# A change to a kernel

A Trainium2 kernel in raw Bass. Each change is traced through the code before it is run; then its result is given, and at the end why.

## The inputs

From the reference program:

~~~python
kernel_name = 'mk_xattn_ffn_d1_seqx_r8_51f745'
~~~

The reference program's inputs, by name, type and shape:

~~~text
x: float32 [8, 128, 512]
ctx_4096: float32 [8, 128, 512]
L0_xattn_Wq: float32 [512, 4096]
L0_xattn_bq: float32 [4096]
L0_xattn_Wkv: float32 [512, 2048]
L0_xattn_bkv: float32 [2048]
L0_xattn_Wo: float32 [4096, 512]
L0_xattn_bo: float32 [512]
L0_ffn_W_base: float32 [512, 512]
L0_ffn_b_base: float32 [512]
L0_ffn_lora_A: float32 [16, 8, 512]
L0_ffn_lora_B: float32 [16, 512, 8]
L0_ffn_router_W: float32 [16, 512]
L0_ffn_router_b: float32 [16]
L0_ffn_domain_prior: float32 [16]
L0_ffn_active: int32 [4]
~~~

## The kernel

This version passes the check below. Parts that the changes do not touch are left out, as marked.

~~~python
from contextlib import ExitStack
import concourse.bass as bass
from concourse import mybir
F32 = mybir.dt.float32
F32R = mybir.dt.float32r
I32 = mybir.dt.int32
ALU = mybir.AluOpType
ACT = mybir.ActivationFunctionType
AX_X = mybir.AxisListType.X
P = 128
B = 8
HID = 512
C = HID // P
G = 8
H = 4
UNITS = G * B
HALF = B // 2 * P
E_TOT, E_ACT, RANK = 16, 4, 8
ER, JR = E_TOT * RANK, E_ACT * RANK
STACK = 3 * JR
BIAS_ROWS = slice(STACK, STACK + 2)
SCALE = float(P) ** -0.5
EPS = 1e-5
# ... lines 24 to 39 stand in the diff
NEXT_ORDER = [("a", 1), ("a", 2), ("b", 1), ("b", 2), ("a", 6), ("b", 6), ("a", 7), ("b", 7),
# ... lines 41 to 44 left out
ORDER = [FIRST_ORDER] + [NEXT_ORDER] * (G - 1)
# ... lines 46 to 50 left out
RING = 7
BLK = P // 4
VALUE_SLOTS = {-4: 0} | {B * g + 4: g + 1 for g in range(G - 1)}
BO_SLOTS = [1, 2, 3, 4, 5, 6, 9, 10]
PAIR = {"a": 0, "b": 1}
SUM_X = (1, 6, 7, 4)
# ... lines 57 to 59 left out
SUM_BLOCK = {5: 0, 6: 1, 7: 2, 3: 3}
# ... lines 61 to 67 left out
def build(nc, x, ctx_t, wq, wk, wv, wo, bq, bk, bv, bo, w_base, b_base, lora_a, lora_b,
          router_w, router_b, prior, active, out):
    stack = ExitStack()
    with stack:
        def sb(name, shape, dt=F32, within=stack):
            return within.enter_context(nc.sbuf_tensor(name, shape, dt))
        def ps(name, shape):
# ... lines 75 to 80 stand in the diff
        wq_hi = sb("wq_hi", [P, RING, 2, P], F32R)
        wq_lo = sb("wq_lo", [P, RING, 2, P], F32R)
        ident = sb("ident", [P, P])
        bias_q = sb("bias_q", [P, G * H])
        bias_k = sb("bias_k", [P, G])
# ... lines 86 to 114 left out
            ctx_raw = sb("ctx_raw", [P, B, C, P], within=early)
        raw_q = sb("raw_q", [P, H, C, P])
        sum_q = sb("sum_q", [P, 2, 4, 2, P])
        with ExitStack() as first:
            ctx_hi = sb("ctx_hi", [P, C, B * P], F32R, first)
            ctx_lo = sb("ctx_lo", [P, C, B * P], F32R, first)
            wk_hi = sb("wk_hi", [P, 2, C, P], F32R, first)
            wk_lo = sb("wk_lo", [P, 2, C, P], F32R, first)
            raw_k = sb("raw_k", [P, 2, C, P], within=first)
            kst = sb("kst", [P, 2, HALF], within=first)
# ... lines 125 to 135 stand in the diff
        ot_lo = sb("ot_lo", [P, 2, H * P], F32R)
        q_two_odd = sb("q_two_odd", [P, H, HALF])
# ... lines 138 to 172 left out
        v_kept = nc.dram_tensor("v_kept", (G, P, B, P), F32, kind="Internal").ap()
# ... lines 174 to 178 left out
        out_ps = ps("out_ps", [P, HID])
        qx_ps = ps("qx_ps", [P, 2, HALF])
# ... lines 181 to 194 stand in the diff
        out_stored = sem("out_stored")
# ... lines 196 to 210 stand in the diff
        sum_step, wq_hi_done, wq_lo_done = sem("sum_step"), sem("wq_hi_done"), sem("wq_lo_done")
        q_done, qx_stored, qy_stored = sem("q_done"), sem("qx_stored"), sem("qy_stored")
        scored, maxed, exped, inverted, normed = (sem(n) for n in (
# ... lines 214 to 222 left out
        x2t_stored, x2hi_stored, x2lo_stored = sem("x2t_stored"), sem("x2hi_stored"), sem("x2lo_stored")
        wb_hi_done, wb_lo_done = sem("wb_hi_done"), sem("wb_lo_done")
        lora_in_done, gate_step, gate_exped = sem("lora_in_done"), sem("gate_step"), sem("gate_exped")
# ... lines 226 to 236 stand in the diff
            return 16 * [k_buffer(m) for m in range(jobs)].count(i)
# ... lines 238 to 262 left out
        def za_ps(b):
            return qx_ps[0:STACK, 1, P:2 * P] if b < 4 else score_ps[0:STACK, 0, 0:P]
        def projects_first(u):
            return u <= LAST + 1 and len(slot_products(u)) < 2
        def by_head(raw):
# ... lines 268 to 274 stand in the diff
        LAST = UNITS - B
        BASE_PARTS = {LAST - 2: (0, 1), LAST - 1: (2, 3)}
        @block.sync
        def _(sp):
# ... lines 279 to 286 stand in the diff
                sp.dma_start(raw_k[:, g % 2, :, :], wk[g, :, :, :]).then_inc(rawk_in[g % 2], 16)
# ... lines 288 to 300 stand in the diff
            def load_q(g, h):
                if g:
                    sp.wait_ge(wq_lo_done, NQ * (g - 1) + 1 + ORDER[g - 1].index(("a" if h < 2 else "b", 4)))
                    sp.wait_ge(sum_step, 8 * (g - 1) + (4 if h < 2 else 8))
                sp.dma_start(raw_q[:, h, :, :], wq[H * g + h, :, :, :]).then_inc(rawq_in[h], 16)
            def load_o(g, h):
                if g:
                    sp.wait_ge(wo_lo_done, H * (g - 1) + h + 1)
# ... lines 309 to 321 stand in the diff
            def swap_x(i):
                sp.wait_ge(x_turned, 4 * i + 4)
                for a in range(H):
                    rows = slice(a * BLK, (a + 1) * BLK)
                    sp.dma_start(x_kept[i, :, a, :].rearrange("(c j) x -> j c x", c=H),
# ... lines 327 to 335 stand in the diff
                sp.wait_ge(turned, t + 1)
                for a in range(H):
                    rows = slice(a * BLK, (a + 1) * BLK)
                    sp.dma_start(kept[:, a, :].rearrange("(c j) x -> j c x", c=H),
                                 turned_32[rows, :, :, :].rearrange("j c h i -> j c (h i)")).then_inc(pt_out, 16)
                if t >= 2:
                    sp.wait_ge(ptlo_stored, t - 1)
                sp.wait_ge(pt_out, 16 * H * (t + 1))
# ... lines 344 to 399 stand in the diff
                    load_values(g + 1)
                if w == 1 and 0 <= g < G - 1:
# ... lines 402 to 421 left out
                if u == LAST - 4:
                    sp.wait_ge(wq_lo_done, NQ * G)
                    sp.dma_start(base_all[BIAS_ROWS, :], b_base.to_broadcast([2, HID])).then_inc(base_in, 16)
                    sp.dma_start(wb_raw, w_base.rearrange("c p n -> p c n")).then_inc(wb_in, 16)
# ... lines 426 to 432 stand in the diff
                    sp.dma_start(lb_raw, lora_b).then_inc(ffn_in, 16)
# ... lines 434 to 438 left out
        def _(pool):
# ... lines 440 to 447 left out
            def minus(dst, a, b):
                return nc.gpsimd.tensor_tensor(dst, a, b, ALU.subtract)
            def ctx_low(b):
                pool.wait_ge(ctx_hi_done, b + 1)
                cols = slice(b * P, (b + 1) * P)
                minus(ctx_lo[:, :, cols], ctx_raw[:, b, :, :], ctx_hi[:, :, cols].bitcast(F32)).then_inc(ctx_lo_late, 1)
# ... lines 454 to 462 stand in the diff
                pool.wait_ge(y_added, b + 1)
                nc.gpsimd.tensor_tensor(y[:, b, :], y[:, b, :], bo_all[:, :], ALU.add).then_inc(bo_added, 1)
            def power(first, count, seen):
                var = mean_rstd[:, first:first + count, 1]
                pool.wait_ge(eps_added, seen)
                nc.gpsimd.tensor_tensor(var, var, minus_half[:, 0:count], ALU.pow).then_inc(rstd_done, 1)
            def x_low(i):
                cols = slice(i * P, (i + 1) * P)
                pool.wait_ge(xhi_stored, 3 * i + 1)
                for k in range(2):
                    ins = minus(blocks_of(xn_lo[:, k, :, cols]), xt[2 * i][:, 2 * k:2 * k + 2, :, :],
                                blocks_of(xn_hi[:, k, :, cols].bitcast(F32)))
                ins.then_inc(xlo_stored, 1)
# ... lines 476 to 483 stand in the diff
                s = [sum_q[:, i, k, :, :] for k in range(4)]
# ... lines 485 to 495 left out
            def low_q(n):
                g, i = divmod(n, NQ)
                pair, prod = ORDER[g][i]
                pool.wait_ge(wq_hi_done, n + 1)
                if prod in RAW_BLOCK:
                    h, c = RAW_BLOCK[prod]
                    src = raw_q[:, 2 * PAIR[pair] + h, c:c + 2, :]
                else:
                    src = sum_q[:, PAIR[pair], SUM_BLOCK[prod], :, :]
                minus(wq_lo[:, n % RING, :, :], src, wq_hi[:, n % RING, :, :].bitcast(F32)).then_inc(wq_lo_done, 1)
            def low_o(g, h):
# ... lines 507 to 534 stand in the diff
                pool.wait_ge(x2hi_stored, b + 1)
                minus(x2_lo[b % 2], x2_t, x2_hi[b % 2].bitcast(F32)).then_inc(x2lo_stored, 1)
# ... lines 537 to 573 left out
        def _(act):
            def copy(dst, src):
                return nc.scalar.activation(dst, src, ACT.Copy)
# ... lines 577 to 604 stand in the diff
                    act.wait_ge(attended, B * (g - 1))
                copy(v_hi[g % 2][:, :, :], v_lo[g % 2][:, :, :].bitcast(F32)).then_inc(v_hi_done, 1)
# ... lines 607 to 612 stand in the diff
                copy(blocks_of(xn_hi[:, 2, :, cols]), xt[2 * i + 1][:, 2:4, :, :]).then_inc(xhi_stored, 1)
            def split_sums(i):
                act.wait_ge(xt_summed, 4 * i + 4)
                copy(xn_hi[:, 3:7, :, i * P:(i + 1) * P], xt_sum[:, :, :, :]).then_inc(xhi_stored, 1)
            def high_q(n):
# ... lines 618 to 661 left out
            def store_pt(t):
# ... lines 663 to 665 left out
                copy(heads(pt_hi[:, :]), by_head(pt_raw[:, t % 2, :, :, :])).then_inc(pthi_stored, 1)
            def store_ot(t):
                act.wait_ge(attended, t + 1)
# ... lines 669 to 714 stand in the diff
# ... lines 715 to 717 left out
                src = qx_ps[:, 0, :].rearrange("p (c n) -> p c n", c=C)
# ... lines 719 to 731 left out
            for u in ALL_SLOTS:
# ... lines 733 to 754 left out
                for g_, i in slot_products(u):
# ... lines 756 to 762 stand in the diff
                    act.wait_ge(az_done, 2)
                    copy(az[:, :, :], qx_ps[:, 1, 0:C * (JR + E_ACT)].rearrange("p (c n) -> p c n", c=C)).then_inc(az_stored, 1)
# ... lines 765 to 786 left out
# ... lines 787 to 793 stand in the diff
# ... lines 794 to 821 left out
            def minus(dst, a, b):
                return nc.vector.tensor_tensor(dst, a, b, ALU.subtract)
            def ctx_low(b):
# ... lines 825 to 833 stand in the diff
                for i in range(count):
                    dve.wait_ge(stats_done, seen + i + 1)
                    nc.vector.bn_aggr(mean_rstd[:, first + i, :], stats[:, first + i, :]).then_inc(aggr_done, 1)
                var = mean_rstd[:, first:first + count, 1]
# ... lines 838 to 852 left out
            def first_norm(j):
                if j:
                    dve.wait_ge(x_turned, j)
                row_norm(norm_x, j, ROWS[j], j // 2 + 1)
                dve.wait_ge(rows_normed, j + 1)
                if j >= 4:
                    dve.wait_ge(x_out, 16 * H)
                nc.vector.transpose(x_32[:, :, j % 4, :, :].rearrange("p c k i -> p k c i"),
                                    norm_x.rearrange("p (k c j) -> p k c j", k=C, c=C)).then_inc(x_turned, 1)
            def x_sums(i):
                one, two = xt[2 * i:2 * i + 2]
# ... lines 864 to 876 stand in the diff
# ... lines 877 to 906 left out
            def store_qy(g, i):
# ... lines 908 to 915 left out
                if prod == 2 and g:
                    dve.wait_ge(scored, B * (g - 1) + 4)
# ... lines 918 to 939 stand in the diff
            def gate_logits(b):
                dve.wait_ge(lora_in_done, b + 1)
                nc.vector.tensor_tensor(gates[:, 0, :], qx_ps[:, 1, JR:JR + E_ACT], gate_bias[:, :],
# ... lines 943 to 1024 left out
        def _(pe):
            def three(dst, terms, start=True, stop=True, onto=False):
                n = len(terms)
                for i, (s_hi, s_lo, m_hi, m_lo) in enumerate(terms):
                    nc.tensor.matmul(dst, s_hi, m_hi, start=start and i == 0, stop=False, skip_group_check=onto)
# ... lines 1030 to 1056 stand in the diff
                ins.then_inc(rows_turned, 1)
            def product(g, i):
                pair, prod = ORDER[g][i]
# ... lines 1060 to 1096 left out
            def project(u):
# ... lines 1098 to 1101 left out
                for h in range(H):
# ... lines 1103 to 1106 left out
                    for i, (s, m) in enumerate(((ot_hi, hi), (ot_hi, lo), (ot_lo, hi))):
                        ins = nc.tensor.matmul(out_ps[:, :], s[:, par, cols], m,
                                               start=(h == 0 and i == 0), stop=(h == H - 1 and i == 2))
                    ins.then_inc(projected, 1)
# ... lines 1111 to 1125 stand in the diff
                if b:
# ... lines 1127 to 1181 left out
            for u in ALL_SLOTS:
# ... lines 1183 to 1190 left out
                if mix is not None:
# ... lines 1192 to 1195 left out
                    if u >= UNITS:
# ... lines 1197 to 1204 stand in the diff
# ... lines 1205 to 1224 left out
    def by_head(w, width):
        return w.reshape(C, P, -1, width).transpose(2, 1, 0, 3)
# ... lines 1227 to 1256 left out
~~~

## The check

Each version is built for the chip and then run in the instruction-level simulator with its race detector on. The run must end, and the outputs must be finite and agree with the reference within bounds. A version can fail by a data race, a semaphore race, a deadlock, NaN or inf, wrong values, a read of memory that it has not written, or a refusal by the build. The simulator fills memory that was never written with NaN and refuses most reads of bytes that still belong to an earlier tile.

## Change 1, to the kernel above

~~~diff
--- before.py
+++ after.py
@@ -24,16 +24,18 @@
 PRIOR_EPS = 1e-12
 LORA_SCALING = 16.0 / 8.0
 WARM_UP = 8
-JOBS = ([("v", b) for b in range(B)] + [("k", n) for n in range(4)]
-        + [job for n in range(B) for job in (("v", B + n), ("k", 4 + n))] + [("k", n) for n in range(12, 16)])
-JOB_AT = {job: n for n, job in enumerate(JOBS)}
-EARLY_JOBS = 28
-JOB_BANK = [n % 4 for n in range(EARLY_JOBS)] + [2, 3, 2, 3]
-LATE_JOBS = {-3: (28, 29), -2: (30, 31)}
+V_ORDER = [1, 2, 6, 7, 4, 5, 3]
+V_PAIRS = B // 2
+V_DONE = len(V_ORDER) * V_PAIRS
+CTX_SUMS = [6, 7, 5, 3]
+K_ORDER = [(0, 0), (1, 0), (0, 1), (1, 1)] + [(g, half) for g in range(2, G) for half in range(2)]
+K_LAST = [K_ORDER.index((g, 1)) for g in range(G)]
+K_BANK = [0, 1] + [m % 4 for m in range(10)] + [2, 3, 2, 3]
+EARLY_K = 12
+LATE_JOBS = {-3: (12, 13), -2: (14, 15)}
+HIGH_K = {K_LAST[g - 2]: g for g in range(2, G)}
 ROWS = [0, 4, 1, 5, 2, 6, 3, 7]
-NORMS = {9: (4, 5), 11: (6, 7)}
-SPLITS = {11: 0, 14: 1, 18: 2, 21: 3}
-SWAPS, READS = {7: 0, 13: 1}, {9: 0, 17: 1}
+SPLITS = {2: 0, 3: 1, 5: 2, 6: 3}
 FIRST_ORDER = [("a", 1), ("b", 1), ("a", 2), ("b", 2), ("a", 6), ("b", 6), ("a", 7), ("b", 7),
                ("a", 4), ("b", 4), ("a", 5), ("b", 5), ("a", 3), ("b", 3)]
 FIRST_SLOTS = [-8, -8, -7, -7, -6, -6, -5, -5, -4, -4, -4, -2, -1, -1]
@@ -75,6 +77,14 @@
             return stack.enter_context(nc.psum_tensor(name, shape, F32))
         def sem(name):
             return stack.enter_context(nc.semaphore(name))
+        with ExitStack() as values:
+            raw_v = sb("raw_v", [P, C, 2, HID], within=values)
+            one_ctx = sb("one_ctx", [P, 2, HALF], within=values)
+            two_wv = sb("two_wv", [P, 2, HID], within=values)
+            sc_hi = sb("sc_hi", [P, 2, 2, HALF], F32R, values)
+            sc_lo = sb("sc_lo", [P, 2, 2, HALF], F32R, values)
+            v_right = sb("v_right", [P, V_PAIRS, HID], within=values)
+            v_lower = sb("v_lower", [P, V_PAIRS, HID], within=values)
         xn_hi = sb("xn_hi", [P, 7, 2, HALF], F32R)
         xn_lo = sb("xn_lo", [P, 7, 2, HALF], F32R)
         y = sb("y", [P, B, HID])
@@ -125,11 +135,14 @@
             x_32 = sb("x_32", [P, C, 4, C, BLK], within=first)
             xt_raw = sb("xt_raw", [P, C, 4, C, BLK], within=first)
             xt_sum = sb("xt_sum", [P, 4, 2, P], within=first)
-            raw_v = sb("raw_v", [P, C, HID], within=first)
-            wv_hi = sb("wv_hi", [P, C, HID], F32R, first)
-            wv_lo = sb("wv_lo", [P, C, HID], F32R, first)
+            spare = sb("spare", [P, 4 * HID], within=first)
+            wv_hi = sb("wv_hi", [P, 2, 2, HID], F32R, first)
+            wv_lo = sb("wv_lo", [P, 2, 2, HID], F32R, first)
             vst = sb("vst", [P, 3, HID], within=first)
             kst_third = sb("kst_third", [P, HALF], within=first)
+        two_ctx = spare[:, 0:2 * HALF].rearrange("p (c n) -> p c n", c=2)
+        three_ctx = spare[:, 2 * HALF:4 * HALF].rearrange("p (c n) -> p c n", c=2)
+        xt_next = spare[:, :].rearrange("p (a r k i) -> p a r k i", a=H, r=H, k=H)
         wo_hi = sb("wo_hi", [P, H, HID], F32R)
         wo_lo = sb("wo_lo", [P, H, HID], F32R)
         ot_hi = sb("ot_hi", [P, 2, H * P], F32R)
@@ -181,14 +194,17 @@
         qy_ps = ps("qy_ps", [P, 2, HALF])
         k_buffers = [kst[:, 0, :], kst[:, 1, :], kst_third[:, :]]
         job_ps = [score_ps[:, 0, :], score_ps[:, 1, :], att_ps[:, :], out_ps[:, :]]
+        vx_ps = [qx_ps[:, 0, :], qx_ps[:, 1, :], qy_ps[:, 0, :], qy_ps[:, 1, :]]
+        bias_in = sem("bias_in")
         small_in, ffn_in, bo_in, base_in, wb_in = (sem(n) for n in ("small_in", "ffn_in", "bo_in", "base_in", "wb_in"))
         ctx_in = [sem(f"ctx_in{b}") for b in range(B)]
         x_in = [sem(f"x_in{j}") for j in range(B)]
-        rawv_in = [sem(f"rawv_in{c}") for c in range(C)]
+        rawv_in, rawv_more = [sem(f"rawv_in{c}") for c in range(C)], [sem(f"rawv_more{i}") for i in range(2)]
         rawk_in = [sem(f"rawk_in{i}") for i in range(2)]
         rawq_in = [sem(f"rawq_in{h}") for h in range(H)]
         rawo_in = [sem(f"rawo_in{h}") for h in range(H)]
-        v_spilled = [sem(f"v_spilled{i}") for i in range(3)]
+        v_spilled, sum_spilled = [sem(f"v_spilled{i}") for i in range(3)], sem("sum_spilled")
+        first_spilled = sem("first_spilled")
         k_spilled = [sem(f"k_spilled{i}") for i in range(3)]
         k_in = [sem(f"k_in{i}") for i in range(2)]
         v_in = [sem(f"v_in{i}") for i in range(2)]
@@ -196,15 +212,18 @@
         const_done, ident_done, sel_step, bias_done = (sem(n) for n in (
             "const_done", "ident_done", "sel_step", "bias_done"))
         ctx_hi_done, ctx_lo_early, ctx_lo_late = sem("ctx_hi_done"), sem("ctx_lo_early"), sem("ctx_lo_late")
-        wv_hi_done, wv_lo_first, wv_lo_second = sem("wv_hi_done"), sem("wv_lo_first"), sem("wv_lo_second")
+        wv_hi_done, wv_lo_done, sc_hi_done, sc_lo_done = (sem(n) for n in (
+            "wv_hi_done", "wv_lo_done", "sc_hi_done", "sc_lo_done"))
+        ctx_step, wv_step = sem("ctx_step"), sem("wv_step")
+        vx_stored, vy_stored = sem("vx_stored"), sem("vy_stored")
         wk_hi_done, wk_lo_done = sem("wk_hi_done"), sem("wk_lo_done")
         v_done, k_done = sem("v_done"), sem("k_done")
-        v_stored, k_stored = sem("v_stored"), sem("k_stored")
+        k_stored = sem("k_stored")
         stats_done, aggr_done, eps_added, rstd_done, rows_normed = (sem(n) for n in (
             "stats_done", "aggr_done", "eps_added", "rstd_done", "rows_normed"))
         rows_turned, xt_summed, x_turned = sem("rows_turned"), sem("xt_summed"), sem("x_turned")
         x_out, xt_in = sem("x_out"), sem("xt_in")
-        xhi_stored, xlo_stored = sem("xhi_stored"), sem("xlo_stored")
+        xhi_stored, xlo_stored, xlo_sums = sem("xhi_stored"), sem("xlo_stored"), sem("xlo_sums")
         prior_picked, prior_logged, gate_bias_done = (sem(n) for n in (
             "prior_picked", "prior_logged", "gate_bias_done"))
         bo_added = sem("bo_added")
@@ -226,11 +245,17 @@
         za_turned, za_hi, zat_stored = sem("za_turned"), sem("za_hi"), sem("zat_stored")
         ffn_done, out_added = sem("ffn_done"), sem("out_added")
         block = stack.enter_context(nc.Block())
-        def job_freed(bank, before=len(JOBS)):
-            kind, m = JOBS[max(n for n in range(before) if JOB_BANK[n] == bank)]
-            return (v_stored if kind == "v" else k_stored), m + 1
-        def v_spills(i, jobs=2 * B):
-            return 16 * len(range(i, jobs, 3))
+        def job_freed(bank, before=len(K_ORDER)):
+            return k_stored, max(m for m in range(before) if K_BANK[m] == bank) + 1
+        def vx_count(prod, p):
+            return V_PAIRS * (1, 6, 7, 4).index(prod) + p + 1
+        def v_spills(i, stored=V_PAIRS):
+            return 16 * len(range(i, stored, 3))
+        def v_products(prod):
+            return V_PAIRS * (V_ORDER.index(prod) + 1)
+        def wv_lows(prod):
+            k = V_ORDER.index(prod)
+            return 2 * k + 2 if k < 2 else k + 3
         def k_buffer(m):
             return m % 3 if m < 12 else m % 2
         def k_spills(i, jobs=2 * G):
@@ -268,7 +293,16 @@
             return raw.rearrange("p a h i -> p h a i")
         def blocks_of(tile):
             return tile.rearrange("p c (a i) -> p c a i", a=H)
-        xt = [by_head(xt_raw[:, :, j % 4, :, :]) for j in range(B)]
+        xt = [by_head((xt_raw if j < 4 else xt_next)[:, :, j % 4, :, :]) for j in range(B)]
+        def ctx_block(tile, i, j):
+            return tile[:, 4 * i:4 * i + 4, 2 * j:2 * j + 2, :].rearrange("p b c n -> p c b n")
+        def by_batch(tile):
+            return tile.rearrange("p c (b n) -> p c b n", b=V_PAIRS)
+        def wv_block(i, j):
+            return raw_v[:, 2 * i:2 * i + 2, j, :]
+        ctx_sum = {5: one_ctx[:, :, :], 6: two_ctx, 7: three_ctx, 3: two_ctx}
+        wv_raw = {1: wv_block(0, 0), 2: wv_block(1, 0), 6: two_wv[:, :, :], 7: wv_block(0, 1), 4: wv_block(1, 0),
+                  5: wv_block(0, 0), 3: wv_block(1, 1)}
         def heads(pt):
             return pt.rearrange("p (h a i) -> p h a i", h=H, a=H)
         ALL_SLOTS = range(FIRST_SLOT, UNITS + 2)
@@ -279,8 +313,9 @@
             def load_ctx(b):
                 sp.dma_start(ctx_raw[:, b, :, :], ctx_t[b, :, :, :]).then_inc(ctx_in[b], 16)
             def load_v(s, c):
-                sp.dma_start(raw_v[:, c, :].rearrange("p (j n) -> p j n", j=2),
-                             wv[2 * s:2 * s + 2, :, c, :].rearrange("j p n -> p j n")).then_inc(rawv_in[c], 16)
+                sp.dma_start(raw_v[:, c, s, :].rearrange("p (j n) -> p j n", j=2),
+                             wv[2 * s:2 * s + 2, :, c, :].rearrange("j p n -> p j n")).then_inc(
+                                 rawv_more[c // 2] if s else rawv_in[c], 16)
             def load_wk(g):
                 if g >= 2:
                     sp.wait_ge(wk_lo_done, g - 1)
@@ -288,13 +323,26 @@
             def load_x(j):
                 b = ROWS[j]
                 sp.dma_start(y[:, b, :], x[:, b, :]).then_inc(x_in[j], 16)
-            def spill_v(m):
-                h, b = divmod(m, B)
-                sp.wait_ge(v_stored, m + 1)
-                sp.dma_start(v_kept[H * h:H * h + H, :, b, :].rearrange("g p n -> p g n"),
-                             vst[:, m % 3, :].rearrange("p (g n) -> p g n", g=H)).then_inc(v_spilled[m % 3], 16)
+            def kept_values(b, half):
+                return v_kept[H * half:H * half + H, :, b, :].rearrange("g p n -> p g n")
+            def spill_first(w):
+                p = w % V_PAIRS
+                if w < V_PAIRS:
+                    sp.wait_ge(vy_stored, p + 1)
+                    sp.dma_start(kept_values(w, 0), v_lower[:, p, :].rearrange("p (g n) -> p g n", g=H)).then_inc(
+                        first_spilled, 16)
+                else:
+                    sp.wait_ge(vx_stored, vx_count(4, p))
+                    sp.dma_start(kept_values(w, 0), vst[:, p % 3, :].rearrange("p (g n) -> p g n", g=H)).then_inc(
+                        v_spilled[p % 3], 16)
+            def spill_second(w):
+                p = w % V_PAIRS
+                sp.wait_ge(vy_stored, V_PAIRS + w + 1)
+                src = (v_lower if w < V_PAIRS else v_right)[:, p, :]
+                sp.dma_start(kept_values(p + V_PAIRS if w < V_PAIRS else p, 1),
+                             src.rearrange("p (g n) -> p g n", g=H)).then_inc(sum_spilled, 16)
             def spill_k(m):
-                g, half = divmod(m, 2)
+                g, half = K_ORDER[m]
                 sp.wait_ge(k_stored, m + 1)
                 sp.dma_start(k_kept[g, :, half * HALF:(half + 1) * HALF], k_buffers[k_buffer(m)]).then_inc(
                     k_spilled[k_buffer(m)], 16)
@@ -309,13 +357,15 @@
                 sp.dma_start(raw_o[:, h, :], wo[H * g + h, :, :]).then_inc(rawo_in[h], 16)
             def load_k(g):
                 for i in range(3):
-                    sp.wait_ge(k_spilled[i], k_spills(i, 2 * g + 2))
+                    sp.wait_ge(k_spilled[i], k_spills(i, K_LAST[g] + 1))
                 if g >= 2:
                     sp.wait_ge(scored, B * (g - 1))
                 sp.dma_start(k_t[g % 2][:, :], k_kept[g, :, :]).then_inc(k_in[g % 2], 16)
             def load_values(g):
                 for i in range(3):
-                    sp.wait_ge(v_spilled[i], v_spills(i, B * (g // H + 1)))
+                    sp.wait_ge(v_spilled[i], v_spills(i))
+                sp.wait_ge(first_spilled, 16 * V_PAIRS)
+                sp.wait_ge(sum_spilled, 16 * 2 * V_PAIRS)
                 if g >= 2:
                     sp.wait_ge(attended, B * (g - 1))
                 sp.dma_start(v_lo[g % 2][:, :, :].bitcast(F32), v_kept[g, :, :, :]).then_inc(v_in[g % 2], 16)
@@ -327,9 +377,9 @@
                                  x_32[rows, :, :, :, :].rearrange("j c r k i -> j c (r k i)")).then_inc(x_out, 16)
             def read_x(i):
                 if i:
-                    sp.wait_ge(xlo_stored, 6)
+                    sp.wait_ge(sc_lo_done, len(CTX_SUMS))
                 sp.wait_ge(x_out, 16 * H * (i + 1))
-                sp.dma_start(xt_raw[:, :, :, :, :].rearrange("p a r k i -> p a (r k i)"),
+                sp.dma_start((xt_next if i else xt_raw[:, :, :, :, :]).rearrange("p a r k i -> p a (r k i)"),
                              x_kept[i, :, :, :]).then_inc(xt_in, 16)
             def swap_blocks(t):
                 kept = pt_kept[t % 2, :, :, :]
@@ -344,56 +394,57 @@
                 sp.dma_start(pt_raw[:, t % 2, :, :, :].rearrange("p a h i -> p a (h i)"),
                              kept).then_inc(pt_in[t % 2], 16)
             load_ctx(0)
-            for c in range(C):
-                load_v(0, c)
-            for b in range(1, B):
+            load_v(0, 0)
+            load_v(0, 1)
+            for b in range(1, 4):
+                load_ctx(b)
+            load_v(0, 2)
+            load_v(0, 3)
+            for b in range(4, B):
                 load_ctx(b)
             load_wk(0)
+            for c in range(C):
+                load_v(1, c)
+            load_wk(1)
+            sp.dma_start(bias_k[:, :], bk).then_inc(bias_in, 16)
             sp.dma_start(act_i[:, :], active.to_broadcast([P, E_ACT])).then_inc(small_in, 16)
             sp.dma_start(prior_in[:, 0:1], prior).then_inc(small_in, 16)
             sp.dma_start(prior_in[:, 1:2], router_b).then_inc(small_in, 16)
             sp.dma_start(bias_q[:, :], bq).then_inc(small_in, 16)
-            sp.dma_start(bias_k[:, :], bk).then_inc(small_in, 16)
             sp.dma_start(bias_v[:, :], bv).then_inc(small_in, 16)
-            load_wk(1)
             for j in range(4):
                 load_x(j)
-            spill_v(0)
-            load_x(4)
-            load_x(5)
-            spill_v(1)
-            load_x(6)
-            load_x(7)
-            spill_v(2)
-            sp.wait_ge(wv_lo_first, C)
-            for c in range(C):
-                load_v(1, c)
-            spill_v(3)
-            spill_v(4)
             load_wk(2)
             load_wk(3)
-            sp.wait_ge(ctx_lo_late, 4)
-            for n in range(5, EARLY_JOBS):
-                kind, m = JOBS[n]
-                if kind == "v":
-                    spill_v(m)
-                else:
-                    spill_k(m)
-                    if m in (2, 4, 6, 8):
-                        load_wk(m // 2 + 3)
-                if n in SWAPS:
-                    swap_x(SWAPS[n])
-                if n in READS:
-                    read_x(READS[n])
-                if n in (14, 17):
-                    for h in ((0, 1) if n == 14 else (2, 3)):
-                        load_q(0, h)
-            sp.wait_ge(v_done, 2 * B)
+            for w in range(V_PAIRS):
+                spill_first(w)
+            spill_k(0)
+            spill_k(1)
+            for j in range(4, B):
+                load_x(j)
+            swap_x(0)
+            for w in range(V_PAIRS, 2 * V_PAIRS):
+                spill_first(w)
+            read_x(0)
+            for w in range(V_PAIRS):
+                spill_second(w)
+            swap_x(1)
+            for w in range(V_PAIRS, 2 * V_PAIRS):
+                spill_second(w)
+            read_x(1)
+            for h in range(H):
+                load_q(0, h)
+            for m in range(2, EARLY_K):
+                spill_k(m)
+                if m in HIGH_K and HIGH_K[m] + 2 < G:
+                    load_wk(HIGH_K[m] + 2)
             load_k(0)
             load_values(0)
             for u in range(FIRST_SLOT, UNITS):
                 g, w = divmod(u, B)
                 if u == -6:
+                    sp.wait_ge(xlo_stored, 8)
+                    sp.wait_ge(xlo_sums, 4)
                     for h in range(H):
                         load_o(0, h)
                 if w == 0 and 1 <= g < G - 1:
@@ -426,7 +477,7 @@
                 if unit(u + 3):
                     swap_blocks(u + 3)
                 for n in LATE_JOBS.get(u, ()):
-                    spill_k(JOBS[n][1])
+                    spill_k(n)
                 if u == LAST - 4:
                     sp.dma_start(la_raw, lora_a).then_inc(ffn_in, 16)
                     sp.dma_start(rw_raw, router_w).then_inc(ffn_in, 16)
@@ -454,9 +505,10 @@
             def low_k(g):
                 pool.wait_ge(wk_hi_done, g + 1)
                 minus(wk_lo[:, g % 2, :, :], raw_k[:, g % 2, :, :], wk_hi[:, g % 2, :, :].bitcast(F32)).then_inc(wk_lo_done, 1)
-            def low_v(c):
-                pool.wait_ge(wv_hi_done, C + c + 1)
-                minus(wv_lo[:, c, :], raw_v[:, c, :], wv_hi[:, c, :].bitcast(F32)).then_inc(wv_lo_second, 1)
+            def low_ctx_sum(prod):
+                j = CTX_SUMS.index(prod)
+                pool.wait_ge(sc_hi_done, j + 1)
+                minus(sc_lo[:, j % 2, :, :], ctx_sum[prod], sc_hi[:, j % 2, :, :].bitcast(F32)).then_inc(sc_lo_done, 1)
             def add_bo(b):
                 if b == 0:
                     pool.wait_ge(bo_in, 16)
@@ -476,8 +528,6 @@
                 pool.wait_ge(xhi_stored, 3 * i + 2)
                 minus(blocks_of(xn_lo[:, 2, :, cols]), xt[2 * i + 1][:, 2:4, :, :],
                       blocks_of(xn_hi[:, 2, :, cols].bitcast(F32))).then_inc(xlo_stored, 1)
-                pool.wait_ge(xhi_stored, 3 * i + 3)
-                minus(xn_lo[:, 3:7, :, cols], xt_sum[:, :, :, :], xn_hi[:, 3:7, :, cols].bitcast(F32)).then_inc(xlo_stored, 1)
             def sums(g, pair):
                 i = PAIR[pair]
                 one, two = raw_q[:, 2 * i, :, :], raw_q[:, 2 * i + 1, :, :]
@@ -507,28 +557,34 @@
                 pool.wait_ge(wo_hi_done, H * g + h + 1)
                 hi, lo = output_homes(g, h)
                 minus(lo, raw_o[:, h, :], hi.bitcast(F32)).then_inc(wo_lo_done, 1)
+            low_k(0)
+            low_ctx_sum(6)
+            low_k(1)
+            low_ctx_sum(7)
             for b in range(4, B):
                 ctx_low(b)
-            low_k(0)
-            low_k(1)
             power(0, 2, 1)
             power(2, 2, 2)
-            for c in range(C):
-                low_v(c)
+            low_ctx_sum(5)
             power(4, 2, 3)
             power(6, 2, 4)
+            low_ctx_sum(3)
             low_k(2)
+            x_low(0)
             low_k(3)
-            x_low(0)
             x_low(1)
+            sums(0, "a")
             low_k(4)
-            sums(0, "a")
             x_low(2)
+            x_low(3)
             low_k(5)
+            low_q(0)
+            low_q(1)
             sums(0, "b")
-            x_low(3)
+            for n in range(2, 4):
+                low_q(n)
             low_k(6)
-            for n in range(RING):
+            for n in range(4, RING):
                 low_q(n)
             low_k(7)
             def x2_low(b):
@@ -577,28 +633,44 @@
             def split_ctx(b):
                 act.wait_ge(ctx_in[b], 16)
                 copy(ctx_hi[:, :, b * P:(b + 1) * P], ctx_raw[:, b, :, :]).then_inc(ctx_hi_done, 1)
-            def high_v(s, c):
-                act.wait_ge(rawv_in[c], 16 * (s + 1))
-                if s:
-                    act.wait_ge(v_done, B)
-                copy(wv_hi[:, c, :], raw_v[:, c, :]).then_inc(wv_hi_done, 1)
+            def high_v_chunk(prod, c):
+                act.wait_ge(rawv_in[2 * (prod - 1) + c], 16)
+                copy(wv_hi[:, prod - 1, c, :], wv_raw[prod][:, c, :]).then_inc(wv_hi_done, 1)
+            def high_v(prod):
+                k = V_ORDER.index(prod)
+                if prod == 3:
+                    act.wait_ge(rawv_more[1], 32)
+                else:
+                    act.wait_ge(wv_step, {6: 2, 7: 3, 4: 4, 5: 1}[prod])
+                act.wait_ge(v_done, V_PAIRS * (k - 1))
+                copy(wv_hi[:, k % 2, :, :], wv_raw[prod]).then_inc(wv_hi_done, 1)
+            def high_ctx_sum(prod):
+                j = CTX_SUMS.index(prod)
+                act.wait_ge(ctx_step, {6: 2, 7: 3, 5: 1, 3: 4}[prod])
+                if j >= 2:
+                    act.wait_ge(v_done, v_products(CTX_SUMS[j - 2]))
+                copy(sc_hi[:, j % 2, :, :], ctx_sum[prod]).then_inc(sc_hi_done, 1)
+            def store_vx(prod, p):
+                act.wait_ge(v_done, v_products(prod) - V_PAIRS + p + 1)
+                if prod == 7:
+                    act.wait_ge(first_spilled, 16 * V_PAIRS)
+                if prod == 4 and p >= 3:
+                    act.wait_ge(v_spilled[p % 3], v_spills(p % 3, p))
+                dst = {1: v_lower[:, p, :], 6: v_right[:, p, :], 7: v_lower[:, p, :], 4: vst[:, p % 3, :]}[prod]
+                copy(dst, vx_ps[p]).then_inc(vx_stored, 1)
             def high_k(g):
                 act.wait_ge(rawk_in[g % 2], 16 * (g // 2 + 1))
                 if g >= 2:
-                    act.wait_ge(k_done, 2 * (g - 1))
+                    act.wait_ge(k_done, K_LAST[g - 2] + 1)
                 copy(wk_hi[:, g % 2, :, :], raw_k[:, g % 2, :, :]).then_inc(wk_hi_done, 1)
-            def store_v(m):
-                act.wait_ge(v_done, m + 1)
-                if m >= 3:
-                    act.wait_ge(v_spilled[m % 3], v_spills(m % 3, m))
-                copy(vst[:, m % 3, :], job_ps[JOB_BANK[JOB_AT[("v", m)]]]).then_inc(v_stored, 1)
             def store_k(m):
                 i = k_buffer(m)
                 act.wait_ge(k_done, m + 1)
                 if k_spills(i, m):
                     act.wait_ge(k_spilled[i], k_spills(i, m))
-                nc.scalar.activation(k_buffers[i], job_ps[JOB_BANK[JOB_AT[("k", m)]]], ACT.Identity,
-                                     bias=bias_k[:, m // 2:m // 2 + 1]).then_inc(k_stored, 1)
+                g = K_ORDER[m][0]
+                nc.scalar.activation(k_buffers[i], job_ps[K_BANK[m]], ACT.Identity,
+                                     bias=bias_k[:, g:g + 1]).then_inc(k_stored, 1)
             def values_high(g):
                 act.wait_ge(v_in[g % 2], 16 * (g // 2 + 1))
                 if g >= 2:
@@ -607,6 +679,9 @@
             def split_x(i):
                 cols = slice(i * P, (i + 1) * P)
                 act.wait_ge(xt_in, 16 * (i // 2 + 1))
+                if i == 0:
+                    act.wait_ge(v_done, V_DONE)
+                    act.wait_ge(sum_spilled, 16 * 2 * V_PAIRS)
                 for k in range(2):
                     ins = copy(blocks_of(xn_hi[:, k, :, cols]), xt[2 * i][:, 2 * k:2 * k + 2, :, :])
                 ins.then_inc(xhi_stored, 1)
@@ -669,46 +744,55 @@
                 nc.scalar.activation(ot_hi[:, t % 2, :], att_ps[:, :], ACT.Identity,
                                      bias=bias_v[:, t // B:t // B + 1]).then_inc(othi_stored, 1)
             split_ctx(0)
-            for c in range(C):
-                high_v(0, c)
-            split_ctx(1)
-            split_ctx(2)
-            split_ctx(3)
-            store_v(0)
+            for c in range(2):
+                high_v_chunk(1, c)
+            for b in range(1, 4):
+                split_ctx(b)
+            for c in range(2):
+                high_v_chunk(2, c)
+            for p in range(V_PAIRS):
+                store_vx(1, p)
+            high_k(0)
+            high_ctx_sum(6)
+            high_k(1)
+            high_v(6)
+            high_ctx_sum(7)
             split_ctx(4)
             split_ctx(5)
-            store_v(1)
+            act.wait_ge(bias_in, 16)
+            store_k(0)
+            high_v(7)
             split_ctx(6)
+            store_k(1)
             split_ctx(7)
-            store_v(2)
-            store_v(3)
-            high_k(0)
-            store_v(4)
-            high_k(1)
-            for m in range(5, B):
-                store_v(m)
-            for c in range(C):
-                high_v(1, c)
-            act.wait_ge(small_in, 6 * 16)
-            for n in range(B, EARLY_JOBS):
-                kind, m = JOBS[n]
-                if kind == "v":
-                    store_v(m)
-                else:
-                    store_k(m)
-                    if m % 2 and m // 2 + 2 < G:
-                        high_k(m // 2 + 2)
-                if n in SPLITS:
-                    split_x(SPLITS[n])
-                if n - 1 in SPLITS:
-                    split_sums(SPLITS[n - 1])
-                if n >= EARLY_JOBS - RING:
-                    high_q(n - EARLY_JOBS + RING)
-                if n == 22:
+            for p in range(V_PAIRS):
+                store_vx(6, p)
+            high_v(4)
+            high_ctx_sum(5)
+            for p in range(V_PAIRS):
+                store_vx(7, p)
+            high_v(5)
+            high_ctx_sum(3)
+            for p in range(V_PAIRS):
+                store_vx(4, p)
+            high_v(3)
+            act.wait_ge(small_in, 5 * 16)
+            for m in range(2, EARLY_K):
+                store_k(m)
+                if m in HIGH_K:
+                    high_k(HIGH_K[m])
+                if m in SPLITS:
+                    split_x(SPLITS[m])
+                    split_sums(SPLITS[m])
+                if m >= 7:
+                    high_q(m - 7)
+                if m == 9:
                     act.wait_ge(prior_picked, 1)
                     nc.scalar.activation(log_prior[:, :], qy_ps[:, 0, 0:E_ACT], ACT.Ln,
                                          bias=prior_eps[:, 0:1]).then_inc(prior_logged, 1)
                     nc.scalar.activation(exp_ahead[:, :], prior_eps[:, :], ACT.Exp)
+            for n in range(EARLY_K - 7, RING):
+                high_q(n)
             act.wait_ge(bias_done, 1)
             def turn_x2(b):
                 act.wait_ge(rows_turned, b + 1)
@@ -756,7 +840,7 @@
                     if ORDER[g_][i][1] in SUM_X:
                         store_qx(g_, i)
                 for n in LATE_JOBS.get(u, ()):
-                    store_k(JOBS[n][1])
+                    store_k(n)
                 if u in VALUE_SLOTS:
                     values_high(VALUE_SLOTS[u])
                 if u == LAST + 1:
@@ -787,7 +871,7 @@
         @block.vector
         def _(dve):
             def selectors():
-                dve.wait_ge(small_in, 6 * 16)
+                dve.wait_ge(small_in, 5 * 16)
                 nc.vector.tensor_scalar(bias_q[:, :], bias_q[:, :], SCALE, None, ALU.mult).then_inc(bias_done, 1)
                 nc.vector.tensor_copy(act_f[:, :], act_i[:, :]).then_inc(sel_step, 1)
                 dve.wait_ge(const_done, 5)
@@ -825,9 +909,53 @@
                 dve.wait_ge(ctx_hi_done, b + 1)
                 cols = slice(b * P, (b + 1) * P)
                 minus(ctx_lo[:, :, cols], ctx_raw[:, b, :, :], ctx_hi[:, :, cols].bitcast(F32)).then_inc(ctx_lo_early, 1)
-            def low_v(c):
-                dve.wait_ge(wv_hi_done, c + 1)
-                minus(wv_lo[:, c, :], raw_v[:, c, :], wv_hi[:, c, :].bitcast(F32)).then_inc(wv_lo_first, 1)
+            def low_v_chunk(prod, c):
+                dve.wait_ge(wv_hi_done, 2 * (prod - 1) + c + 1)
+                minus(wv_lo[:, prod - 1, c, :], wv_raw[prod][:, c, :], wv_hi[:, prod - 1, c, :].bitcast(F32)
+                      ).then_inc(wv_lo_done, 1)
+            def low_v(prod):
+                k = V_ORDER.index(prod)
+                dve.wait_ge(wv_hi_done, wv_lows(prod))
+                minus(wv_lo[:, k % 2, :, :], wv_raw[prod], wv_hi[:, k % 2, :, :].bitcast(F32)).then_inc(wv_lo_done, 1)
+            def sum_ctx(prod):
+                if prod == 5:
+                    for b in range(4, B):
+                        dve.wait_ge(ctx_in[b], 16)
+                    nc.vector.tensor_tensor(by_batch(ctx_sum[5]), ctx_block(ctx_raw, 1, 0), ctx_block(ctx_raw, 1, 1),
+                                            ALU.add).then_inc(ctx_step, 1)
+                elif prod == 6:
+                    dve.wait_ge(ctx_step, 1)
+                    minus(by_batch(ctx_sum[6]), by_batch(ctx_sum[5]), ctx_block(ctx_raw, 0, 0)).then_inc(ctx_step, 1)
+                elif prod == 7:
+                    minus(by_batch(ctx_sum[7]), ctx_block(ctx_raw, 0, 0), ctx_block(ctx_raw, 1, 0)).then_inc(ctx_step, 1)
+                else:
+                    dve.wait_ge(ctx_step, 2)
+                    dve.wait_ge(sc_lo_done, 1)
+                    minus(by_batch(ctx_sum[3]), ctx_block(ctx_raw, 0, 1), by_batch(ctx_sum[3])).then_inc(ctx_step, 1)
+            def sum_wv(prod):
+                if prod == 5:
+                    dve.wait_ge(rawv_more[0], 32)
+                    dve.wait_ge(wv_lo_done, wv_lows(1))
+                    minus(wv_raw[5], wv_block(0, 1), wv_block(0, 0)).then_inc(wv_step, 1)
+                elif prod == 6:
+                    dve.wait_ge(rawv_more[1], 32)
+                    dve.wait_ge(wv_step, 1)
+                    minus(wv_raw[6], wv_block(1, 1), wv_raw[5]).then_inc(wv_step, 1)
+                elif prod == 7:
+                    minus(wv_raw[7], wv_block(1, 1), wv_block(0, 1)).then_inc(wv_step, 1)
+                else:
+                    dve.wait_ge(wv_step, 2)
+                    dve.wait_ge(wv_lo_done, wv_lows(2))
+                    minus(wv_raw[4], wv_block(1, 0), wv_raw[6]).then_inc(wv_step, 1)
+            def store_first(p):
+                dve.wait_ge(v_done, V_PAIRS + p + 1)
+                dve.wait_ge(vx_stored, p + 1)
+                nc.vector.tensor_tensor(v_lower[:, p, :], job_ps[p], v_lower[:, p, :], ALU.add).then_inc(vy_stored, 1)
+            def add_vy(prod, p):
+                dve.wait_ge(v_done, v_products(prod) - V_PAIRS + p + 1)
+                dve.wait_ge(vx_stored, vx_count(7 if prod == 5 else 6, p))
+                dst = (v_lower if prod == 5 else v_right)[:, p, :]
+                nc.vector.tensor_tensor(dst, job_ps[p], dst, ALU.add).then_inc(vy_stored, 1)
             def row_stats(j, b):
                 nc.vector.bn_stats(stats[:, j, :], y[:, b, :]).then_inc(stats_done, 1)
             def row_aggr(first, count, seen):
@@ -864,13 +992,17 @@
                 t = [blocks_of(xt_sum[:, k, :, :]) for k in range(4)]
                 dve.wait_ge(xt_in, 16 * (i // 2 + 1))
                 if i:
-                    dve.wait_ge(xlo_stored, 3 * i)
+                    dve.wait_ge(xlo_sums, i)
                 minus(t[0], two[:, 0:2, :, :], one[:, 0:2, :, :]).then_inc(xt_summed, 1)
                 minus(t[2], two[:, 2:4, :, :], two[:, 0:2, :, :]).then_inc(xt_summed, 1)
                 dve.wait_ge(xt_summed, 4 * i + 1)
                 minus(t[1], two[:, 2:4, :, :], t[0]).then_inc(xt_summed, 1)
                 dve.wait_ge(xt_summed, 4 * i + 3)
                 minus(t[3], one[:, 2:4, :, :], t[1]).then_inc(xt_summed, 1)
+            def x_sums_low(i):
+                cols = slice(i * P, (i + 1) * P)
+                dve.wait_ge(xhi_stored, 3 * i + 3)
+                minus(xn_lo[:, 3:7, :, cols], xt_sum[:, :, :, :], xn_hi[:, 3:7, :, cols].bitcast(F32)).then_inc(xlo_sums, 1)
             def maxes(u):
                 dve.wait_ge(scored, u + 1)
                 nc.vector.tensor_reduce(neg_max[:, u % 2, :], score_ps[:, u % 2, :].rearrange("p (h m) -> p h m", h=H),
@@ -918,22 +1050,51 @@
                 nc.vector.scalar_tensor_tensor(dst, qy_ps[:, k, :], SCALE, other, ALU.mult,
                                                ALU.add).then_inc(qy_stored, 1)
             ctx_low(0)
-            for c in range(C):
-                low_v(c)
+            for c in range(2):
+                low_v_chunk(1, c)
             for b in range(1, 4):
                 ctx_low(b)
+            for c in range(2):
+                low_v_chunk(2, c)
+            sum_ctx(5)
+            sum_ctx(6)
+            sum_wv(5)
+            sum_wv(6)
+            sum_ctx(7)
+            low_v(6)
+            store_first(0)
+            sum_wv(7)
+            store_first(1)
+            low_v(7)
+            store_first(2)
+            store_first(3)
+            sum_wv(4)
+            sum_ctx(3)
             selectors()
             pair_stats(0)
             pair_stats(1)
+            low_v(4)
             for j in range(4):
                 first_norm(j)
+            low_v(5)
+            add_vy(5, 0)
+            add_vy(5, 1)
+            low_v(3)
+            add_vy(5, 2)
+            add_vy(5, 3)
             pair_stats(2)
+            add_vy(3, 0)
             pair_stats(3)
-            for n in range(B, EARLY_JOBS):
-                for j in NORMS.get(n, ()):
-                    first_norm(j)
-                if n in SPLITS:
-                    x_sums(SPLITS[n])
+            add_vy(3, 1)
+            first_norm(4)
+            add_vy(3, 2)
+            first_norm(5)
+            add_vy(3, 3)
+            first_norm(6)
+            first_norm(7)
+            for i in range(B // 2):
+                x_sums(i)
+                x_sums_low(i)
             dve.wait_ge(prior_logged, 1)
             nc.vector.tensor_tensor(gate_bias[:, :], qy_ps[:, 0, E_ACT:2 * E_ACT], log_prior[:, :],
                                     ALU.add).then_inc(gate_bias_done, 1)
@@ -1030,27 +1191,43 @@
                     nc.tensor.matmul(dst, s_hi, m_lo, start=False, stop=False, skip_group_check=onto)
                     ins = nc.tensor.matmul(dst, s_lo, m_hi, start=False, stop=stop and i == n - 1, skip_group_check=onto)
                 return ins
-            def job(n):
-                kind, m = JOBS[n]
-                if n >= 4:
-                    pe.wait_ge(*job_freed(JOB_BANK[n], n))
-                if kind == "k":
-                    g, half = divmod(m, 2)
-                    cols = slice(half * HALF, (half + 1) * HALF)
-                    pe.wait_ge(wk_lo_done, g + 1)
-                    three(job_ps[JOB_BANK[n]], [(wk_hi[:, g % 2, c, :], wk_lo[:, g % 2, c, :], ctx_hi[:, c, cols],
+            def key_job(m):
+                g, half = K_ORDER[m]
+                if m < 2:
+                    pe.wait_ge(vy_stored, m + 1)
+                elif m < 6:
+                    pe.wait_ge(vy_stored, 2 * V_PAIRS + K_BANK[m] + 1)
+                else:
+                    pe.wait_ge(*job_freed(K_BANK[m], m))
+                cols = slice(half * HALF, (half + 1) * HALF)
+                pe.wait_ge(wk_lo_done, g + 1)
+                pe.wait_ge(ctx_lo_late if half else ctx_lo_early, 4)
+                three(job_ps[K_BANK[m]], [(wk_hi[:, g % 2, c, :], wk_lo[:, g % 2, c, :], ctx_hi[:, c, cols],
                                            ctx_lo[:, c, cols]) for c in range(C)]).then_inc(k_done, 1)
+            def value_product(prod, p):
+                k = V_ORDER.index(prod)
+                b = p + V_PAIRS if prod == 4 else p
+                cols = slice(b * P, (b + 1) * P)
+                if prod in (1, 2, 4):
+                    pe.wait_ge(*((ctx_lo_late, p + 1) if prod == 4 else (ctx_lo_early, p + 1)))
+                    first = 0 if prod == 1 else 2
+                    rows = [(ctx_hi[:, first + c, cols], ctx_lo[:, first + c, cols]) for c in range(2)]
                 else:
-                    s, b = divmod(m, B)
-                    cols = slice(b * P, (b + 1) * P)
-                    if s == 0:
-                        pe.wait_ge(*((ctx_lo_early, b + 1) if b < 4 else (ctx_lo_late, b - 3)))
-                    for c in range(C):
-                        if b == 0:
-                            pe.wait_ge(wv_lo_second if s else wv_lo_first, c + 1)
-                        ins = three(job_ps[JOB_BANK[n]], [(ctx_hi[:, c, cols], ctx_lo[:, c, cols], wv_hi[:, c, :],
-                                                           wv_lo[:, c, :])], start=c == 0, stop=c == C - 1)
-                    ins.then_inc(v_done, 1)
+                    j = CTX_SUMS.index(prod)
+                    pe.wait_ge(sc_lo_done, j + 1)
+                    rows = [(sc_hi[:, j % 2, c, cols], sc_lo[:, j % 2, c, cols]) for c in range(2)]
+                if prod in (6, 7, 4):
+                    pe.wait_ge(vx_stored, vx_count({6: 1, 7: 6, 4: 7}[prod], p))
+                elif prod == 5:
+                    pe.wait_ge(*((k_stored, p + 1) if p < 2 else (vy_stored, p + 1)))
+                elif prod == 3:
+                    pe.wait_ge(vy_stored, V_PAIRS + p + 1)
+                bank = vx_ps[p] if prod in (1, 6, 7, 4) else job_ps[p]
+                for c in range(2):
+                    pe.wait_ge(wv_lo_done, wv_lows(prod) - (1 - c if k < 2 else 0))
+                    ins = three(bank, [(*rows[c], wv_hi[:, k % 2, c, :], wv_lo[:, k % 2, c, :])],
+                                start=c == 0 and prod in (1, 2, 5), stop=c == 1, onto=prod in (6, 7, 4, 3))
+                ins.then_inc(v_done, 1)
             def turn_rows(src, dst):
                 for c in range(C):
                     ins = nc.tensor.transpose(dst[:, c * P:(c + 1) * P], src[:, c * P:(c + 1) * P], ident[:, :])
@@ -1111,15 +1288,23 @@
             pe.wait_ge(ident_done, 1)
             for _ in range(WARM_UP):
                 nc.tensor.matmul(qx_ps[:, 0, 0:P], ident[:, :], ident[:, :], start=True, stop=True)
-            for n in range(EARLY_JOBS):
-                job(n)
-                if n == 21:
+            for prod in V_ORDER:
+                for p in range(V_PAIRS):
+                    value_product(prod, p)
+                if prod == 2:
+                    key_job(0)
+                    key_job(1)
+            pe.wait_ge(vx_stored, 4 * V_PAIRS)
+            for m in range(2, EARLY_K):
+                key_job(m)
+                if m == 8:
                     pe.wait_ge(sel_step, 9)
                     for i in range(2):
                         ins = nc.tensor.matmul(qy_ps[:, 0, i * E_ACT:(i + 1) * E_ACT], prior_rows[:, i, :],
                                                sel_e[:, :], start=True, stop=True)
                     ins.then_inc(prior_picked, 1)
-            pe.wait_ge(xlo_stored, 12)
+            pe.wait_ge(xlo_stored, 8)
+            pe.wait_ge(xlo_sums, 4)
             pe.wait_ge(gate_bias_done, 1)
             def turn_x2(b):
                 pe.wait_ge(rows_normed, B + b + 1)
@@ -1197,8 +1382,8 @@
                         turn_za(mix)
                 for g, i in slot_products(u):
                     product(g, i)
-                for n in LATE_JOBS.get(u, ()):
-                    job(n)
+                for m in LATE_JOBS.get(u, ()):
+                    key_job(m)
                 if unit(u) and projects_first(u):
                     project(u)
                 if u == LAST + 1:
~~~

### Trace

1. The hunks, in order:
   - Constants: `JOBS` gives way to `V_ORDER=[1,2,6,7,4,5,3]`, `CTX_SUMS=[6,7,5,3]`, `K_ORDER`, `K_BANK`, `HIGH_K` and `SPLITS`.
   - SBUF: `values` (raw_v, one_ctx, two_wv, sc_hi, sc_lo, v_right, v_lower) is freed before xn_hi/xn_lo. In `first`, `spare` replaces raw_v and wv_hi/wv_lo are reshaped.
   - PSUM and semaphores: `vx_ps` over qx/qy, plus bias_in, first_spilled, sum_spilled, sc_*_done, ctx_step, wv_step, vx_stored, vy_stored, xlo_sums.
   - Helpers: counts, block views, `ctx_sum`, `wv_raw`.
   - SP: new loads, spills, swap/read order and `load_k`/`load_values` waits; the waits on ctx_lo_late 4 and v_done 2B are removed.
   - Pool: `low_ctx_sum` replaces `low_v`; order changed.
   - ACT: `high_v`, `high_ctx_sum`, `store_vx`, new order.
   - DVE: sums, lows, `store_first`, `add_vy`, `x_sums_low`, new order.
   - PE: `value_product`, `key_job`, new order.

2. Space. `values` is raw_v 16 KiB, one_ctx 4, two_wv 4, sc_hi 8, sc_lo 8, v_right 8, v_lower 8: 56 KiB. xn_hi and xn_lo are 28 KiB each, also 56 KiB. In `first`, spare/wv_hi/wv_lo are 8 KiB each, as were the three they replace. There is no growth.

3. Algebra. S1=A21+A22, S2=S1-A11, S3=A11-A21, S4=A12-S2; T1=B12-B11, T2=B22-T1, T3=B22-B12, and `wv_raw[4]` is B21-T2. The vx banks hold P1, then P1+P6, +P7, +P4. The last is C21, which `spill_first(4..7)` stores at batches 4-7, half 0. v_lower first takes P1+P2=C11, later U3+P5=C22. v_right takes U2+P5+P3=C12. The destinations in `spill_second` agree. The values are right.

4. Accumulation bits. P1 starts each vx bank at c==0, and products 6, 7 and 4 pass start=False. Does another matmul clear the bank between them? The prior matmuls in qy_ps come only at m==8, after `pe.wait_ge(vx_stored, 4 * V_PAIRS)`. The Trainium skill's PSUM page says a matmul without first_mm adds where the bit is set, and P1 set the bits on its columns. P5 restarts the job banks and P3 adds to them. This closes.

5. Bank reuse. key_job(0) and key_job(1) wait for vy_stored 1 and 2. P5 waits for k_stored 1, 2 and then vy_stored 3, 4. P3 waits for vy_stored 5..8. key_job(2..5) use banks 0..3 and wait for vy_stored 9..12; m=6 uses bank 0 and waits for k_stored 3. Each reader of a bank is covered.

6. Overlay of xn on `values`. `split_x(0)` waits for `v_done, V_DONE` (28) and sum_spilled 128. v_done 28 needs wv_lo_done 9 and sc_lo_done 4, so the raw_v, two_wv and one_ctx readers are done. The spills have read v_right and v_lower. No race here.

7. Removed SP waits. `load_q(0,h)` may land where ctx_raw was. It follows `spill_second(7)`, which waits for vy_stored 4+7+1=12, hence v_done 28, hence P4's ctx_lo_late 4. `read_x(1)` into spare waits for sc_lo_done 4, which covers the readers of two_ctx. The homes of k_t and v_lo are left out, so that placement stays undecided.

8. Weight counts. wv_hi_done and wv_lo_done run 1,2 (prod 1), 3,4 (prod 2), 5 (6), 6 (7), 7 (4), 8 (5), 9 (3). `wv_lows` gives 2,4,5,6,7,8,9. `high_v` k=2 waits for v_done 4, and k=6 for v_done 20, which frees its slot. These agree.

9. Progress at the start. PE runs P1 and P2. DVE does low_v(6), then store_first(0), sum_wv(7), store_first(1), low_v(7). low_v(7) needs ACT's high_v(7), behind store_k(0), which needs key_job(0), which needs vy_stored 1 from store_first(0). That store precedes low_v(7) on DVE, so there is no cycle. split_ctx(7) follows store_k(1), which needs vy_stored 2 and wk_lo_done 2. Pool issues low_k(1) before ctx_low(4), so this also moves.

10. Middle. Pool passes ctx_low(4..7), then power(0,2,1) and power(2,2,2), fed by DVE pair_stats(0) and pair_stats(1). low_ctx_sum(5) gives sc_lo_done 3. ACT's store_vx(4,3) waits for v_spilled[0] 16, from spill_first(4), which follows swap_x(0) and its x_turned 4. first_norm(0..3) come before low_v(5) on DVE, so this closes. high_v(3) needs v_done 20, which P4 gives. DVE then does add_vy(5,0), add_vy(5,1), low_v(3), add_vy(5,2), add_vy(5,3), pair_stats(2). v_done is now 24.

11. Does the last product move? DVE next issues `add_vy(3, 0)`, then `pair_stats(3)`. With prod 3, `dve.wait_ge(v_done, v_products(prod) - V_PAIRS + p + 1)` is 28-4+0+1=25. Only value_product(3,0) on PE can raise v_done from 24 to 25. It first runs `pe.wait_ge(sc_lo_done, j + 1)` with j=CTX_SUMS.index(3)=3, a wait for 4.

12. Who makes sc_lo_done 4? The increments come only from `low_ctx_sum`, called for 6, 7, 5 and 3. The fourth is `low_ctx_sum(3)`, and Pool places it after `power(4, 2, 3)` and `power(6, 2, 4)`. The latter runs `pool.wait_ge(eps_added, seen)` with seen=4.

13. Who makes eps_added 4? The bodies of the aggregation tail and `pair_stats` are partly left out. The printed calls are four Pool powers with seen 1..4 over rows 0,2,4,6 and four DVE `pair_stats(0..3)`. The fourth group, entries 6 and 7, therefore comes from `pair_stats(3)`. After pair_stats(2) the count is 3. Could first_norm(4..7) supply it? Those stand even later on DVE.

14. The ring closes. DVE in add_vy(3,0) waits for PE's P3 with p=0. PE waits for Pool's sc_lo_done 4. Pool waits in power(6,2,4) for eps_added 4. DVE would supply that in pair_stats(3), behind add_vy(3,0). A wait blocks everything behind it in each engine's stream, so no schedule escapes. ACT adds no way out: high_ctx_sum(3) only raises sc_hi_done.

15. Remaining places. The small_in count is now 5 DMAs and both printed waits say 5*16; bias_k has its own bias_in. load_wk(4) waits for wk_lo_done 3, which comes from low_k(2), itself behind the stuck power on Pool, so SP would stall too. x_sums_low waits for xhi_stored 3i+3, which matches three ACT increments per i. Nothing here fails before the ring.

16. Weighing. The algebra, banks, overlays and counts close. The undecided placements in left-out lines are only possible faults. The four-link wait between DVE, PE, Pool and DVE again is met on every schedule, before the value phase ends. The forecast is a hang with v_done at 24, sc_lo_done at 3 and eps_added at 3.

Verdict before the run: it deadlocks (chance of passing: 4 in 100).

### Result

The version deadlocked.

~~~text
DeadlockException: Deadlock detected!
simulate(): machine quiescent with 16 timeline(s) still parked — deadlock:
  Core 0: PL waits for DVE, DVE waits for PE, PE waits for PL.
  Core 0: PL is stuck at I-990 (TensorTensor, kernel.py:520): eps_added (Sem173) is 
~~~

## Trying a fix

Steps 11 to 14 found it: PL's eps_added (Sem173) wait at kernel.py:520 fits step 13's `power(6, 2, 4)`; DVE waiting for PE is `add_vy(3, 0)`, and PE waiting for PL is sc_lo_done 4. The message is cut after "eps_added (Sem173) is", so its count is not shown.

~~~diff
--- before.py
+++ after.py
@@ -567,7 +567,7 @@
             power(2, 2, 2)
             low_ctx_sum(5)
+            low_ctx_sum(3)
             power(4, 2, 3)
             power(6, 2, 4)
-            low_ctx_sum(3)
             low_k(2)
             x_low(0)
~~~

`low_ctx_sum(3)` needs only sc_hi_done 4, which ACT reaches through v_done 16 and ctx_step 4, neither behind the last two powers. PE then gets sc_lo_done 4, P3 runs, DVE passes `add_vy(3, 0)` and reaches `pair_stats(3)`, so `power(6, 2, 4)` moves. Counts and space stay the same, and the printed waits of the key phase close. The remaining risk is a race or placement in left-out lines that the hang hid. Chance of passing: 77 in 100.

The patched version passed the check.

The run confirms that no deadlock remains and that no race was reported in this order; the patched version was not run on a chip. The patch cures the fault, since `low_ctx_sum(3)` no longer stands behind the waits for eps_added 3 and 4. It still stands behind those for 1 and 2, which `pair_stats(0)` and `pair_stats(1)` meet before any product of P3 is awaited. Both later powers now stand behind the wait for sc_hi_done 4. Another place to mend is DVE's order, `pair_stats(3)` before `add_vy(3, 0)`.

## Why change 1 failed

The rule that decides comes from the code: a wait stops everything behind it in its engine's stream. Before the change DVE ran `pair_stats(2)` and `pair_stats(3)` straight after `first_norm(3)`, with no wait on v_done between them, so Pool's powers did not depend on a later product. A chip would hang too; the Trainium skill's page on debugging hangs names an unsatisfiable set of semaphore waits as a cause.

The trace in hindsight. The forecast was right, and by the real cause: steps 11 to 14 walk the ring, and step 14 closes it.

Step 15 is right that SP stalls and that load_wk(4) could not pass, but SP never gets that far. It stops earlier at `swap_x(1)`, which waits for x_turned 8, while `first_norm(4)` sits behind `add_vy(3, 0)`. Step 16 also miscounts when it says "four-link": the ring has three waits, DVE on PE, PE on Pool and Pool on DVE.

Step 13 rests partly on left-out lines, since the eps_added increment and the body of `pair_stats` are not printed; the message supports it by naming eps_added and DVE. Step 7's doubt about where k_t and v_lo lie is not settled by the failing run; the patched version, which leaves those lines alone, ran without a race being reported.

To carry over. When a change interleaves two chains of work on the same in-order engines, follow each wait to the call that supplies its count. Then check that this call does not stand behind another wait that can be met only after the first wait has passed, as `pair_stats(3)` did behind `add_vy(3, 0)`.
